# A change to a kernel

A Trainium2 kernel in raw Bass. Each change is traced through the code before it is run; then its result is given, and at the end why.

## The kernel

This version passes the check below. Parts that the changes do not touch are left out, as marked.

~~~python
from contextlib import ExitStack
import concourse.bass as bass
from concourse import mybir
F32 = mybir.dt.float32
F16 = mybir.dt.float16
BF16 = mybir.dt.bfloat16
ALU = mybir.AluOpType
ACT = mybir.ActivationFunctionType
AX = mybir.AxisListType
P = 128
IMG = 32
T = IMG * IMG
NT = T // P
C = 384
NC_ = C // P
NH = 6
HD = 64
NPAIR = NH // 2
BANK = 512
NREL = 2 * IMG - 1
# ... lines 21 to 23 left out
FA, FB = 32, 12
# ... lines 25 to 35 left out
def slot(h):
    return (h % 2) * NPAIR + h // 2
def own(h):
    return slice(0, HD) if h % 2 == 0 else slice(HD, P)
def other(h):
    return slice(HD, P) if h % 2 == 0 else slice(0, HD)
def crows(h):
    return slice(0, HD + 1) if h % 2 == 0 else slice(0, P)
def mrow(h):
    return HD if h % 2 == 0 else 0
class Mem:
    def xin_hi(self, c, t0, t1):
        return self.xin[:, t0:t1, c * P:(c + 1) * P].bitcast(F16)[:, :, 0:P]
    def xin_lo(self, c, t0, t1):
        return self.xin[:, t0:t1, c * P:(c + 1) * P].bitcast(F16)[:, :, P:2 * P]
def allocate(nc, ctx, m):
# ... lines 52 to 57 left out
    m.bqk = sb("bqk", [P, 2 * NPAIR], F32)
    m.bv = sb("bv", [P, C], F32)
    m.bv16 = sb("bv16", [IMG + 1, C], F16)
    m.ones16 = sb("ones16", [IMG + 1, P], F16)
    m.bo = [sb(f"bo{n}", [P, C], F32) for n in range(2)]
    m.rel_hi = sb("rel_hi", [P, 2, NREL], F16)
    m.rel_lo = sb("rel_lo", [P, 2, NREL], F16)
# ... lines 65 to 82 left out
    m.qa = sb("qa", [P, NH, T], F16)
    m.qb = sb("qb", [P, NH, T], F16)
# ... lines 85 to 101 left out
    m.ps = ctx.enter_context(nc.psum_tensor("ps", [P, 8, BANK], F32))
# ... lines 103 to 111 left out
def constants(nc, ctx, m, d, stored):
# ... lines 113 to 121 left out
    for i, w in enumerate((d.wq, d.wk, d.wv)):
        pieces.append((w.rearrange("(k p) n -> p k n", p=P), m.wqkv_hi[1][:, :, i * C:(i + 1) * C], m.wqkv_lo[1][:, :, i * C:(i + 1) * C]))
    for n, w in enumerate((d.proj_w, d.wo)):
# ... lines 125 to 132 left out
    st = Stage(nc, ctx, "const", ["tables_in", "biases_in", "bias_hi", "hi_done", "lo_done", "filled", "shaped", "rel_mm", "rel_out", "rel_hi", "c1_mm",
                                  "c1_out", "c1_hi", "cp_mm", "cp_out"])
    with st as (block, tables_in, biases_in, bias_hi, hi_done, lo_done, filled, shaped, rel_mm, rel_out, rel_hi, c1_mm, c1_out, c1_hi, cp_mm, cp_out):
        @block.sync
        def _(sp):
            sp.sem_inc(stored, STORES)
            for i, r in enumerate((d.rel_h, d.rel_h, d.rel_w, d.rel_w)):
# ... lines 140 to 142 left out
            for i, (src, _, _) in enumerate(pieces):
                if i >= NS:
                    sp.wait_ge(lo_done, i - NS + 1)
                sp.dma_start(stage[i % NS], src).then_inc(loads[i % NS], 16)
        @block.scalar
        def _(act):
            act.dma_start(m.bqk[:, :], d.qkv_b[0:2 * C].rearrange("(m p) -> p m", p=P), allow_slow_non_contiguous=True).then_inc(biases_in, 16)
            for dst, src in ((m.bv, d.qkv_b[2 * C:3 * C]), (m.bo[0], d.proj_b), (m.bo[1], d.bo),
                             (m.cf2, d.c_fc_2.rearrange("a b -> (a b)")), (m.cp2, d.c_proj_2.rearrange("a b -> (a b)"))):
                act.dma_start(dst[:, :], src.partition_broadcast(P)).then_inc(biases_in, 16)
            act.dma_start(m.xin[:, :, :], d.x_tiles[0]).then_inc(biases_in, 16)
            for i, (_, hi, _) in enumerate(pieces):
                act.wait_ge(loads[i % NS], 16 * (i // NS + 1))
                nc.scalar.activation(hi, stage[i % NS], ACT.Copy).then_inc(hi_done, 1)
# ... lines 157 to 162 left out
        def _(dve):
            for i, (_, hi, lo) in enumerate(pieces):
                dve.wait_ge(hi_done, i + 1)
                nc.vector.tensor_tensor(lo, stage[i % NS], hi, ALU.subtract).then_inc(lo_done, 1)
            dve.wait_ge(rel_mm, 2)
            nc.vector.tensor_scalar(relf, m.ps[:, 0, 0:2 * NREL].rearrange("p (a b) -> p a b", a=2), 1.0 / SCALE, None, ALU.mult).then_inc(rel_out, 1)
            dve.wait_ge(rel_out, 1)
            nc.vector.tensor_copy(m.rel_hi[:, :, :], relf).then_inc(rel_hi, 1)
            dve.wait_ge(rel_hi, 1)
            nc.vector.tensor_tensor(m.rel_lo[:, :, :], relf, m.rel_hi[:, :, :], ALU.subtract)
# ... lines 173 to 181 left out
            nc.vector.tensor_copy(m.bv16[IMG:IMG + 1, :], m.bv[IMG:IMG + 1, :]).then_inc(bias_hi, 1)
            dve.wait_ge(bias_hi, 1)
            nc.vector.tensor_tensor(m.bv16[IMG:IMG + 1, :], m.bv[IMG:IMG + 1, :], m.bv16[IMG:IMG + 1, :], ALU.subtract)
# ... lines 185 to 187 left out
        def _(pool):
# ... lines 189 to 218 left out
            for base_h in (HD, 0):
                s = slice(0, NPAIR) if base_h == HD else slice(NPAIR, NH)
                kh = m.ka0[base_h:base_h + IMG, s, :].rearrange("p s (a b) -> p s a b", a=IMG)
                kw = m.ka0[base_h + IMG:base_h + 2 * IMG, s, :].rearrange("p s (a b) -> p s a b", a=IMG)
                carve(kh, ALU.not_equal, 1.0, 0, [[0, NPAIR], [-1, IMG], [0, IMG]], 1)
                carve(kw, ALU.not_equal, 1.0, 0, [[0, NPAIR], [0, IMG], [-1, IMG]], 1)
# ... lines 225 to 229 left out
        def _(pe):
            pe.wait_ge(shaped, 1)
            pe.wait_ge(tables_in, 16 * 6)
            for i in range(2):
                nc.tensor.matmul(m.ps[:, 0, i * NREL:(i + 1) * NREL], rel2[:, 2 * i:2 * i + 2, :].rearrange("p a b -> p (a b)"), anti,
                                 start=True, stop=True).then_inc(rel_mm, 1)
# ... lines 236 to 249 left out
    def at(self, name, n):
        return self.image * self.each[name] + n
# ... lines 252 to 255 left out
class Norm:
    COUNTS = dict(transposed=6, copied=6, stats=6, agg=3, mean_mm=1, mean_out=1, dev=2, dev2=1, var_mm=1, var_eps=1, rstd=1, shift=1,
                  normed=6, hi=6, lo=6)
    def __init__(self, nc, m, s):
        self.nc, self.m, self.s = nc, m, s
        self.mean_g, self.dev, self.tvar, self.veps, self.rstd, self.shift = (m.small[:, i, 0:NC_] for i in range(6))
        self.temp = [buf[:, NC_ - 1, :].bitcast(F32) for buf in (m.hT, m.lT)]
# ... lines 263 to 265 left out
    def transposes(self, pe, n, bank):
        c, hf = n // 2, n % 2
        for t in range(4 * hf, 4 * hf + 4):
            mm = self.nc.tensor.transpose(self.m.ps[:, bank, (t % 4) * P:(t % 4 + 1) * P], self.m.xin[:, t, c * P:(c + 1) * P], self.m.ident[:, :])
        return mm
# ... lines 271 to 277 left out
    def average(self, pe, bank, value):
        for i in range(NC_):
            for k in range(NC_):
                mm = self.nc.tensor.matmul(self.m.ps[:, bank, i:i + 1], self.m.group[:, k, i * P:(i + 1) * P], value(k),
                                           start=(k == 0), stop=(k == NC_ - 1))
        return mm
# ... lines 284 to 305 left out
    def normalise(self, act, n):
        c, s = n // 2, self.s
        if n == 0:
            act.wait_ge(s["shift"], s.at("shift", 1))
        if n >= 2:
            act.wait_ge(s["lo"], s.at("lo", n - 1))
        self.nc.scalar.activation(tiles(self.temp[n % 2]), self.unit(n), ACT.Identity, scale=self.rstd[:, c:c + 1],
                                  bias=self.shift[:, c:c + 1]).then_inc(s["normed"], 1)
    def high(self, act, n):
        c, hf = n // 2, n % 2
        act.wait_ge(self.s["normed"], self.s.at("normed", n + 1))
        self.nc.scalar.activation(self.m.xin_hi(c, 4 * hf, 4 * hf + 4), tiles(self.temp[n % 2]), ACT.Copy).then_inc(self.s["hi"], 1)
    def low(self, pool, n):
        c, hf = n // 2, n % 2
        half = slice(4 * hf, 4 * hf + 4)
        pool.wait_ge(self.s["hi"], self.s.at("hi", n + 1))
        self.nc.gpsimd.tensor_tensor(self.m.xin_lo(c, 4 * hf, 4 * hf + 4), tiles(self.temp[n % 2]), self.m.xin_hi(c, 4 * hf, 4 * hf + 4),
                                     ALU.subtract).then_inc(self.s["lo"], 1)
def first_image(nc, ctx, m, norm, qkv):
    s = norm.s
    with nc.Block() as block:
        @block.tensor
        def _(pe):
            for n in range(2 * NC_):
                norm.transposes(pe, n, n).then_inc(s["transposed"], 1)
            norm.means(pe, 6).then_inc(s["mean_mm"], 1)
            norm.variances(pe, 7).then_inc(s["var_mm"], 1)
            pe.wait_ge(s["lo"], s.at("lo", 2 * NC_))
            for i in range(2 * NPAIR):
                qkv.pair_products(pe, i)
        @block.scalar
        def _(act):
            for n in range(2 * NC_):
                act.wait_ge(s["transposed"], s.at("transposed", n + 1))
                norm.copy(act, n, n)
            for n in range(2 * NC_):
                norm.normalise(act, n)
                norm.high(act, n)
            for i in range(2 * NPAIR):
                qkv.pair_high(act, i)
        @block.vector
        def _(dve):
            for n in range(2 * NC_):
                dve.wait_ge(s["copied"], s.at("copied", n + 1))
                norm.stats(dve, n, n).then_inc(s["stats"], 1)
                if n % 2 == 1:
                    dve.wait_ge(s["stats"], s.at("stats", n + 1))
                    norm.aggregate(dve, n // 2)
            dve.wait_ge(s["mean_mm"], s.at("mean_mm", 1))
            norm.mean_out(dve, 6).then_inc(s["mean_out"], 1)
            dve.wait_ge(s["mean_out"], s.at("mean_out", 1))
            norm.deviations(dve)
            dve.wait_ge(s["var_mm"], s.at("var_mm", 1))
            norm.eps(dve, 7).then_inc(s["var_eps"], 1)
            norm.shifts(dve)
            for i in range(2 * NPAIR):
                qkv.pair_low(dve, i)
        @block.gpsimd
        def _(pool):
            pool.wait_ge(s["var_eps"], s.at("var_eps", 1))
            norm.root(pool)
# ... lines 367 to 373 stand in the diff
        self.ka = m.ka0 if layer == 0 else m.qb
        self.order = (0, 1, 2, 3, 4, 5) if layer == 0 else (0, 3, 1, 4, 2, 5)
        self.bank = (6, 4, 2, 4, 2, 4) if layer == 0 else (0, 2, 4, 6, 0, 2)
        self.before = (0, 0, 0, 4, 6, 8) if layer == 0 else (0, 0, 0, 0, 2, 4)
    def high(self, k, t0, t1):
        return self.m.xin_hi(k, t0, t1) if self.layer == 0 else self.m.hT[:, k, t0 * P:t1 * P]
    def low(self, k, t0, t1):
        return self.m.xin_lo(k, t0, t1) if self.layer == 0 else self.m.lT[:, k, t0 * P:t1 * P]
    def out2(self, i):
        return flat(self.m.ps[:, self.bank[i]:self.bank[i] + 2, :])
    def pair_products(self, pe, i, input_ready=None, part=(0, 2 * 3 * NC_)):
        nc, m, s = self.nc, self.m, self.s
        if self.before[i] and part[0] == 0:
            pe.wait_ge(s["lo"], s.at("lo", self.before[i]))
        steps = [(w, x, k) for k in range(NC_) for w, x in ((self.wh, self.high), (self.wh, self.low), (self.wl, self.high))]
        if input_ready is None:
            order = [(n, j) for n in range(len(steps)) for j in range(2)]
        else:
            order = [(n, j) for j in range(2) for n in range(len(steps))]
        for n, j in order[part[0]:part[1]]:
            w, x, k = steps[n]
            if input_ready is not None and n % 3 == 0:
                input_ready(pe, j, k)
            mm = nc.tensor.matmul(m.ps[:, self.bank[i] + j, :], w[:, k, self.order[i] * P:(self.order[i] + 1) * P], x(k, 4 * j, 4 * j + 4),
                                  start=(n == 0), stop=(n == len(steps) - 1))
        if part[1] == len(order):
            mm.then_inc(s["mm"], 1)
    def fill(self, pe, begin, end):
        each = 2 * 3 * NC_
        for i in range(begin // each, (end - 1) // each + 1):
            self.pair_products(pe, i, part=(max(begin - i * each, 0), min(end - i * each, each)))
    def pair_high(self, act, i, heads=(0, 1)):
        nc, m, s = self.nc, self.m, self.s
        act.wait_ge(s["mm"], s.at("mm", i + 1))
        f = self.order[i]
        for e in heads:
            h = 2 * (f % NPAIR) + e
            dst = m.qa if f < NPAIR else self.ka
            if self.layer == 0:
                nc.scalar.activation(dst[own(h), slot(h), :], self.out2(i)[own(h), :], ACT.Identity, bias=m.bqk[own(h), f:f + 1]).then_inc(s["hi"], 1)
            else:
                nc.scalar.activation(dst[own(h), slot(h), :], self.out2(i)[own(h), :], ACT.Copy).then_inc(s["hi"], 1)
    def pair_low(self, dve, i, heads=(0, 1)):
        nc, m, s, layer = self.nc, self.m, self.s, self.layer
        f = self.order[i]
        for e in heads:
            h = 2 * (f % NPAIR) + e
            is_q = f < NPAIR
            src = m.qa if is_q else self.ka
            if layer == 0:
                dst = m.qb[own(h), slot(h), :] if is_q else m.kc[own(h), slot(h), :]
            else:
                dst = m.qa[other(h), slot(h), :] if is_q else m.kc[own(h), slot(h), :]
            dve.wait_ge(s["hi"], s.at("hi", 2 * i + e + 1))
            if layer == 0:
                last = nc.vector.scalar_tensor_tensor(dst, self.out2(i)[own(h), :], m.bqk[own(h), f:f + 1], src[own(h), slot(h), :],
                                                      ALU.add, ALU.subtract)
            else:
                last = nc.vector.tensor_tensor(dst, self.out2(i)[own(h), :], src[own(h), slot(h), :], ALU.subtract)
            if is_q:
                last = nc.vector.tensor_copy(m.qc[own(h), slot(h), :], src[own(h), slot(h), :])
            elif layer == 1:
                last = nc.vector.tensor_copy(self.ka[other(h), slot(h), :], src[own(h), slot(h), :])
# ... lines 437 to 471 stand in the diff
        self.nc.scalar.activation(dst, src, ACT.Copy).then_inc(self.s["rel_hi"], 1)
    def rel_low(self, dve, r):
        dve.wait_ge(self.s["rel_hi"], self.s.at("rel_hi", r + 1))
        src, hi = self.rel_views(r, self.m.qa)
        _, lo = self.rel_views(r, self.m.qb)
        self.nc.vector.tensor_tensor(lo, src, hi, ALU.subtract).then_inc(self.s["rel_lo"], 1)
    def v_products(self, pe, t):
        nc, m, s = self.nc, self.m, self.s
        if t == 0 and self.layer == 1:
            pe.wait_ge(s["lo"], s.at("lo", 8))
        if t >= 2:
            pe.wait_ge(s["v32"], s.at("v32", t - 1))
        steps = [(x, w, k) for k in range(NC_) for x, w in ((self.high, self.wh), (self.high, self.wl), (self.low, self.wh))]
        for n, (x, w, k) in enumerate(steps):
            mm = nc.tensor.matmul(m.ps[:, 6 + t % 2, 0:C], flat_tile(x(k, t, t + 1)), w[:, k, 2 * C:3 * C],
                                  start=(n == 0), stop=(self.layer == 1 and n == len(steps) - 1))
        if self.layer == 0:
            mm = nc.tensor.matmul(m.ps[:, 6 + t % 2, 0:C], m.ones16[:, :], m.bv16[:, :], start=False, stop=True)
        mm.then_inc(s["v_mm"], 1)
    def v_high(self, act, t):
        nc, m, s = self.nc, self.m, self.s
        act.wait_ge(s["v_mm"], s.at("v_mm", t + 1))
        nc.scalar.activation(m.v[:, t, :, 0:HD], m.ps[:, 6 + t % 2, 0:C].rearrange("p (h d) -> p h d", d=HD), ACT.Copy)
        nc.scalar.activation(m.o[:, t, :], m.ps[:, 6 + t % 2, 0:C], ACT.Copy).then_inc(s["v32"], 1)
    def v_low(self, pool, t):
        pool.wait_ge(self.s["v32"], self.s.at("v32", t + 1))
        self.nc.gpsimd.tensor_tensor(self.m.v[:, t, :, HD + 1:VW], self.m.o[:, t, :].rearrange("p (h d) -> p h d", d=HD), self.m.v[:, t, :, 0:HD],
                                     ALU.subtract).then_inc(self.s["v_lo"], 1)
def flat_tile(ap):
    return ap if len(ap.shape) == 2 else ap.rearrange("p t q -> p (t q)")
class Attention:
    COUNTS = (dict(scores=48, exp=48, hi_act=24, hi_pool=24, pl_dve=24, pl_pool=24, pv=48, use=116, free=116, combined=6, nm=6, row=96, recip=12,
                   out=12, ot_hi=6),
              dict(scores=36, exp=36, hi_act=18, hi_pool=18, pl_dve=18, pl_pool=18, pv=36, use=84, free=84, combined=6, nm=6, row=96, recip=12,
                   out=12, ot_hi=6))
    def __init__(self, nc, m, layer, s, proj, norm=None, next_in=None):
        self.nc, self.m, self.layer, self.s, self.proj, self.norm_, self.next_in = nc, m, layer, s, proj, norm, next_in
        self.ka = m.ka0 if layer == 0 else m.qb
        self.causal = layer == 1
        if self.causal:
            self.groups = [(hf, kt, max(hf * BANK, kt * P)) for hf in range(2) for kt in range(0, 4 * (hf + 1), 2)]
            self.tiles = [(qt, kh, min(BANK, (qt + 1) * P - kh * BANK)) for qt in range(NT) for kh in range(2) if (qt + 1) * P > kh * BANK]
            self.both = slice(4, NT)
        else:
            self.groups = [(hf, kt, hf * BANK) for hf in range(2) for kt in range(0, NT, 2)]
            self.tiles = [(qt, kh, BANK) for qt in range(NT) for kh in range(2)]
            self.both = slice(0, NT)
        G = self.NG = len(self.groups)
        self.NTL = len(self.tiles)
        self.N = NH * G
        self.last_of_half = {g for g in range(G) if g == G - 1 or self.groups[g + 1][0] != self.groups[g][0]}
        self.prologue = [("max", 0, n) for n in range(self.NTL)]
        steps = [[] for _ in range(self.N)]
        if self.causal:
            self.prologue += [("max", 1, n) for n in range(self.NTL)]
            self.prologue.insert(self.NTL + ROW_AFTER, ("row", 0))
            ends = [0, 0] + [h * G - ROW_LEAD for h in range(2, NH)]
        else:
            ends = [0] + [h * G - ROW_LEAD for h in range(1, NH)]
            steps[0].append(("row", 0))
        for h in range(1, NH):
            begin, end = ends[h - 1], ends[h]
            if end > begin:
                for n in range(self.NTL):
                    steps[begin + n * (end - begin) // self.NTL].append(("max", h, n))
            steps[end].append(("row", h))
        for c in range(NC_ - 1):
            for hf in range(2):
                steps[(2 * c + 2) * G + LAG + 1 + hf].append(("ot", c, hf))
        self.norm_at = {}
        if norm is not None:
            for n in range(2 * NC_):
                steps[NORM_STEPS[0] + 2 * n].append(("unit", n))
            steps[NORM_STEPS[1]].append(("mean",))
            steps[NORM_STEPS[1] + 2].append(("variance",))
            self.norm_at = {NORM_STEPS[2] + 2 * n: n for n in range(2 * NC_)}
        for st in steps:
            st.sort(key=lambda u: (u != ("row", 0), u[0] != "max"))
        self.beside_v = (0, 0, 0, 2, 8, 14, 20, 25, len(self.prologue)) if self.causal else (0, 0, 0, 0, 0, 0, 6, len(self.prologue))
        self.uses_at = steps
        self.tail = [("ot", NC_ - 1, hf) for hf in range(2)]
        self.index = {}
        for u in self.prologue + [u for st in steps for u in st] + self.tail:
            self.index[u] = len(self.index)
        assert norm is None and not self.causal or self.COUNTS[layer]["use"] == len(self.index) and self.COUNTS[layer]["scores"] == self.N
        ahead = (4, 5, 0, 1, 2, 3) if self.causal else (4, 5, 0, 1)
        self.banks = [ahead[r % len(ahead)] if r < len(self.prologue) else 4 + r % 2 for r in range(len(self.index))]
        self.last_use = [max((q for q in range(r) if self.banks[q] == self.banks[r]), default=None) for r in range(len(self.index))]
        self.scores_after = [max((q for q, bank in enumerate(self.banks) if bank in (2 * i, 2 * i + 1)), default=None) for i in range(2)]
    def even(self, i):
        return i % 2 == 0
    def wait_hi(self, eng, i):
        name = "hi_act" if self.even(i) else "hi_pool"
        eng.wait_ge(self.s[name], self.s.at(name, i // 2 + 1))
    def wait_lo(self, eng, i):
        name = "pl_pool" if self.even(i) else "pl_dve"
        eng.wait_ge(self.s[name], self.s.at(name, i // 2 + 1))
    def cols(self, i):
        hf, _, q0 = self.groups[i % self.NG]
        return (hf + 1) * BANK - q0
    def prologue_part(self, t):
        return self.prologue[self.beside_v[t]:self.beside_v[t + 1]]
    def early(self, i):
        return [u for u in self.uses_at[i][:2] if u[0] == "max" or u == ("row", 0)]
    def late(self, i):
        return self.uses_at[i][len(self.early(i)):]
    def bank(self, u):
        return self.banks[self.index[u]]
    def use(self, pe, u):
        nc, m, s, r = self.nc, self.m, self.s, self.index[u]
        if self.last_use[r] is not None:
            pe.wait_ge(s["free"], s.at("free", self.last_use[r] + 1))
        bank = self.bank(u)
        if u[0] == "max":
            _, h, n = u
            qt, kh, w = self.tiles[n]
            sl = slot(h)
            diag = self.causal and (qt + 1) * P - kh * BANK <= BANK
            if diag:
                nc.tensor.matmul(m.ps[:, bank, w - P:w], m.identb[:, :], m.mask_qk[:, :], start=True, stop=False, skip_group_check=True)
            mm = nc.tensor.matmul(m.ps[:, bank, 0:w], m.qa[:, sl, qt * P:(qt + 1) * P], self.ka[:, sl, kh * BANK:kh * BANK + w],
                                  start=not diag, stop=True, skip_group_check=True)
        elif u[0] == "row":
            _, h = u
            pe.wait_ge(s["nm"], s.at("nm", h + 1))
            mm = nc.tensor.transpose(m.ps[0:NT, bank, 0:P // 2].bitcast(F16), m.nm[:, h % 2, :], m.ident16[:, :])
        elif u[0] == "unit":
            if u[1] == 0:
                pe.wait_ge(self.next_in, 16 * self.norm_.s.image)
            mm = self.norm_.transposes(pe, u[1], bank)
        elif u[0] == "mean":
            mm = self.norm_.means(pe, bank)
        elif u[0] == "variance":
            mm = self.norm_.variances(pe, bank)
        else:
            _, c, hf = u
            pe.wait_ge(s["out"], s.at("out", 4 * c + 3 + hf))
            for t in range(4 * hf, 4 * hf + 4):
                mm = nc.tensor.transpose(m.ps[:, bank, (t % 4) * P:(t % 4 + 1) * P], m.o[:, t, c * P:(c + 1) * P], m.ident[:, :])
        mm.then_inc(s["use"], 1)
    def score_tiles(self, pe, i):
        nc, m, s = self.nc, self.m, self.s
        h, g = i // self.NG, i % self.NG
        hf, kt0, q0 = self.groups[g]
        w = self.cols(i)
        sl = slot(h)
        if i >= 2:
            pe.wait_ge(s["exp"], s.at("exp", i - 1))
        elif self.scores_after[i] is not None:
            pe.wait_ge(s["free"], s.at("free", self.scores_after[i] + 1))
        q = slice(q0, q0 + w)
        outs = [m.ps[:, 2 * (i % 2) + j, 0:w] for j in range(2)]
        keys = [slice((kt0 + j) * P, (kt0 + j + 1) * P) for j in range(2)]
        for j in range(2):
            nc.tensor.matmul(outs[j], self.ka[:, sl, keys[j]], m.qa[:, sl, q], start=True, stop=False)
            if self.layer == 0:
                nc.tensor.matmul(outs[j], self.ka[:, sl, keys[j]], m.qb[:, sl, q], start=False, stop=False)
            d0 = (kt0 + j) * P - q0
            if self.causal and 0 <= d0 < w:
                nc.tensor.matmul(outs[j][:, d0:d0 + P], m.identb[:, :], m.mask_kq[:, :], start=False, stop=False, skip_group_check=True)
        if g == 0:
            pe.wait_ge(s["row"], s.at("row", 16 * (h + 1)))
        for j in range(2):
            mm = nc.tensor.matmul(outs[j], m.kc[crows(h), sl, keys[j]], m.qc[crows(h), sl, q], start=False, stop=True)
        mm.then_inc(s["scores"], 1)
    def weighted_values(self, pe, i):
# ... lines 638 to 642 left out
        if i == 0:
            pe.wait_ge(self.proj.s["v_lo"], self.proj.s.at("v_lo", NT))
# ... lines 645 to 649 left out
        for j in range(2):
            kt = kt0 + j
            for qt in range(q0 // P, 4 * (hf + 1)):
                if self.causal and qt < kt:
# ... lines 654 to 660 left out
        for n, (c0, w, e, v) in enumerate(work):
            mm = nc.tensor.matmul(m.ps[:, 6 + half % 2, c0:c0 + w], e, v, start=(first and n == 0),
                                  stop=(g in self.last_of_half and n == len(work) - 1), skip_group_check=True)
        mm.then_inc(s["pv"], 1)
# ... lines 665 to 695 left out
    def scalar(self, act):
# ... lines 697 to 714 left out
        if self.norm_at:
            act.wait_ge(self.norm_.s["lo"], self.norm_.s.at("lo", 2 * NC_))
        for u in self.tail:
            self.ot_high(act, u)
    def release(self, dve, u):
        nc, m, s, r = self.nc, self.m, self.s, self.index[u]
        bank = self.bank(u)
# ... lines 722 to 750 left out
        else:
            _, c, hf = u
            dve.wait_ge(s["ot_hi"], s.at("ot_hi", 2 * c + hf + 1))
            half = slice(hf * BANK, (hf + 1) * BANK)
            nc.vector.tensor_tensor(m.lT[:, c, half], m.ps[:, bank, :], m.hT[:, c, half], ALU.subtract).then_inc(s["free"], 1)
    def combine(self, dve, h):
        nc, m, s, both = self.nc, self.m, self.s, self.both
# ... lines 758 to 767 left out
    def normalise(self, dve, i):
# ... lines 769 to 774 left out
        if half == 0:
            dve.wait_ge(self.proj.s["v_lo"], self.proj.s.at("v_lo", NT))
# ... lines 777 to 816 left out
class OutProjection:
    BANKS = (0, 1, 2, 3, 6, 7, 0, 1)
    COUNTS = dict(biased=8, mm=8, added=8, stats=8, mv=8, eps=2, rstd=2, shift=2, normed=8)
# ... lines 820 to 825 left out
    def bias_tiles(self, pool, i):
        if i == 3:
            pool.wait_ge(self.x_in, 16 * (self.s.image + 1))
        if i % 4 == 3 and i // 4 < NT:
            self.bias(pool, slice(i // 4, i // 4 + 1))
    def products(self, pe, t, channels):
        nc, m, a = self.nc, self.m, self.attn
        steps = [(x, w, k) for k in channels for x, w in ((m.hT, m.wo_hi[self.layer]), (m.hT, m.wo_lo[self.layer]), (m.lT, m.wo_hi[self.layer]))]
        if channels[0] == 0:
# ... lines 835 to 839 left out
            else:
                pe.wait_ge(self.s["added"], self.s.at("added", t - 5))
        if channels[-1] == NC_ - 1:
            a.outputs_ready(pe, NC_ - 1, t // 4)
        for n, (x, w, k) in enumerate(steps):
            mm = nc.tensor.matmul(m.ps[:, self.BANKS[t], 0:C], x[:, k, t * P:(t + 1) * P], w[:, k, :],
                                  start=(channels[0] == 0 and n == 0), stop=(channels[-1] == NC_ - 1 and n == len(steps) - 1))
        if channels[-1] == NC_ - 1:
            mm.then_inc(self.s["mm"], 1)
# ... lines 849 to 856 left out
    def add(self, dve, t):
# ... lines 858 to 860 left out
        dve.wait_ge(s["mm"], s.at("mm", t + 1))
        nc.vector.tensor_tensor(m.x[:, t, :], m.ps[:, self.BANKS[t], 0:C], m.x[:, t, :], ALU.add).then_inc(s["added"], 1)
    def statistics(self, dve, t):
        dve.wait_ge(self.s["added"], self.s.at("added", t + 1))
# ... lines 865 to 868 left out
    def eps(self, dve, hf):
        dve.wait_ge(self.s["mv"], self.s.at("mv", 4 * (hf + 1)))
        t = slice(4 * hf, 4 * hf + 4)
        self.nc.vector.tensor_scalar(self.m.ln[:, 0, t], self.m.mv[:, t, 1], 1e-5, None, ALU.add).then_inc(self.s["eps"], 1)
    def root(self, pool, hf):
        t = slice(4 * hf, 4 * hf + 4)
        pool.wait_ge(self.s["eps"], self.s.at("eps", hf + 1))
        self.nc.gpsimd.tensor_tensor(self.m.ln[:, 1, t], self.m.ln[:, 0, t], self.m.minus_half[:, t], ALU.pow).then_inc(self.s["rstd"], 1)
    def shift(self, dve, hf):
        t = slice(4 * hf, 4 * hf + 4)
# ... lines 879 to 900 left out
class LayerNorm:
    BANKS = ((4, 5, 2), (3, 6, 7))
    COUNTS = dict(transposed=6, hi=6, lo=6)
    def __init__(self, nc, m, s, proj):
        self.nc, self.m, self.s, self.proj = nc, m, s, proj
    def tensor(self, pe, hf):
        m = self.m
        for c in range(NC_):
            if hf == 0 and c == 2:
                pe.wait_ge(self.proj.s["added"], self.proj.s.at("added", 3))
            for t in range(4 * hf, 4 * hf + 4):
                pe.wait_ge(self.proj.s["normed"], self.proj.s.at("normed", t + 1))
                mm = self.nc.tensor.transpose(m.ps[:, self.BANKS[hf][c], (t % 4) * P:(t % 4 + 1) * P], m.o[:, t, c * P:(c + 1) * P], m.ident[:, :])
            mm.then_inc(self.s["transposed"], 1)
    def high(self, act, hf, c):
        act.wait_ge(self.s["transposed"], self.s.at("transposed", 3 * hf + c + 1))
        self.nc.scalar.activation(self.m.hT[:, c, hf * BANK:(hf + 1) * BANK], self.m.ps[:, self.BANKS[hf][c], :], ACT.Copy).then_inc(self.s["hi"], 1)
# ... lines 918 to 926 left out
    def low(self, dve, hf, c):
        half = slice(hf * BANK, (hf + 1) * BANK)
        dve.wait_ge(self.s["hi"], self.s.at("hi", 3 * hf + c + 1))
        self.nc.vector.tensor_tensor(self.m.lT[:, c, half], self.m.ps[:, self.BANKS[hf][c], :], self.m.hT[:, c, half], ALU.subtract).then_inc(self.s["lo"], 1)
# ... lines 931 to 934 left out
    def ready(self, pe, j, k):
        pe.wait_ge(self.s["lo"], self.s.at("lo", 3 * j + k + 1))
class FeedForward:
    NHID = RING
    PAIRS = NF // 2
    BANKS = (6, 6, 6, 6, 0, 1, 0, 1)
    COUNTS = dict(scaled=8, summed=8, offset=2, x2=8, x2_t=2, x2_hi=4, x2_lo=2, up=12, act=12, each=12, o2=2, spread=8, added=8)
# ... lines 942 to 947 left out
    def scale(self, pool, t):
        pool.wait_ge(self.proj.s["added"], self.proj.s.at("added", t + 1))
# ... lines 950 to 954 left out
    def norm(self, dve, hf):
        nc, m, s = self.nc, self.m, self.s
        half = slice(4 * hf, 4 * hf + 4)
# ... lines 958 to 980 left out
    def x2_transposes(self, pe, hf):
        for t in range(4 * hf, 4 * hf + 4):
            pe.wait_ge(self.s["x2"], self.s.at("x2", t + 1))
            mm = self.nc.tensor.transpose(self.m.ps[0:FA, hf, (t % 4) * P:(t % 4 + 1) * P], self.x2[:, t, :], self.m.ident[:, :])
        mm.then_inc(self.s["x2_t"], 1)
    def x2_high(self, act, hf):
        half = slice(hf * BANK, (hf + 1) * BANK)
# ... lines 988 to 990 left out
    def x2_low(self, dve, hf):
        half = slice(hf * BANK, (hf + 1) * BANK)
        dve.wait_ge(self.s["x2_hi"], self.s.at("x2_hi", 2 * (hf + 1)))
        self.nc.vector.tensor_tensor(self.stack[FA:2 * FA, half], self.m.ps[0:FA, hf, :], self.stack[0:FA, half], ALU.subtract).then_inc(self.s["x2_lo"], 1)
    def up(self, pe, i):
# ... lines 996 to 1001 left out
        for j in range(2):
            mm = self.nc.tensor.matmul(m.ps[:, j, :], m.c1[:, (f + j) * P:(f + j + 1) * P], self.stack[:, hf * BANK:(hf + 1) * BANK],
                                       start=True, stop=True)
        mm.then_inc(s["up"], 1)
# ... lines 1006 to 1010 left out
    def down(self, pe, i):
# ... lines 1012 to 1014 left out
        for j in range(2):
            q = (f + j) % 4
            mm = self.nc.tensor.matmul(m.ps[q * FA:(q + 1) * FA, 6 + hf, :], m.cp[:, f + j, :], m.p32[:, i % self.NHID, j, :],
                                       start=(f + j < 4), stop=(f + j >= NF - 4), skip_group_check=True)
        mm.then_inc(s["each"], 1)
    def o2_out(self, dve, hf):
        dve.wait_ge(self.s["each"], self.s.at("each", self.PAIRS * (hf + 1)))
        self.nc.vector.tensor_copy(self.o2[:, hf * BANK:(hf + 1) * BANK], self.m.ps[:, 6 + hf, :]).then_inc(self.s["o2"], 1)
    def spread(self, pe, t):
        if t % 4 == 0:
            pe.wait_ge(self.s["o2"], self.s.at("o2", t // 4 + 1))
        if t in (1, 2, 3):
            pe.wait_ge(self.s["added"], self.s.at("added", t))
        elif t in (4, 5):
            pe.wait_ge(self.s["act"], self.s.at("act", 2 * self.PAIRS))
        elif t >= 6:
            pe.wait_ge(self.s["added"], self.s.at("added", t - 1))
        self.nc.tensor.matmul(self.m.ps[:, self.BANKS[t], 0:C], self.o2[:, t * P:(t + 1) * P], self.m.spread[:, :], start=True, stop=True).then_inc(self.s["spread"], 1)
    def add(self, dve, t):
        dve.wait_ge(self.s["spread"], self.s.at("spread", t + 1))
        self.nc.vector.tensor_tensor(self.m.x[:, t, :], self.m.ps[:, self.BANKS[t], 0:C], self.m.x[:, t, :], ALU.add).then_inc(self.s["added"], 1)
    def store(self, sp, out_ap, stored):
        for hf in range(2):
            t = slice(4 * hf, 4 * hf + 4)
            sp.wait_ge(self.s["added"], self.s.at("added", 4 * (hf + 1)))
            sp.dma_start(out_ap[:, t, :], self.m.x[:, t, :]).then_inc(stored, 16)
class Dram:
    pass
class Image:
    pass
def build(nc, x, qkv_w, qkv_b, proj_w, proj_b, rel_h, rel_w, wq, wk, wv, wo, bo, c_fc_1, c_fc_2, c_proj_1, c_proj_2, out):
    d = Dram()
    d.qkv_w, d.qkv_b, d.proj_w, d.proj_b, d.rel_h, d.rel_w = qkv_w, qkv_b, proj_w, proj_b, rel_h, rel_w
    d.wq, d.wk, d.wv, d.wo, d.bo = wq, wk, wv, wo, bo
    d.c_fc_1, d.c_fc_2, d.c_proj_1, d.c_proj_2 = c_fc_1, c_fc_2, c_proj_1, c_proj_2
    images = x.shape[0]
    d.x_tiles = x.rearrange("b h w c -> b (h w) c").rearrange("b (t p) c -> b p t c", p=P)
    out_tiles = out.rearrange("b h w c -> b (h w) c").rearrange("b (t p) c -> b p t c", p=P)
    with ExitStack() as ctx:
        m = Mem()
        allocate(nc, ctx, m)
        stored = ctx.enter_context(nc.semaphore("stored"))
        constants(nc, ctx, m, d, stored)
        x_in = ctx.enter_context(nc.semaphore("x_in"))
        next_in = ctx.enter_context(nc.semaphore("next_in"))
        norm_s = Counters(nc, ctx, "gn", **Norm.COUNTS)
        qkv0_s, qkv1_s = (Counters(nc, ctx, f"qkv{n}", **Projections.COUNTS[n]) for n in range(2))
        attn0_s, attn1_s = (Counters(nc, ctx, f"attn{n}", **Attention.COUNTS[n]) for n in range(2))
        proj0_s, proj1_s = (Counters(nc, ctx, f"proj{n}", **OutProjection.COUNTS) for n in range(2))
        ln_s = Counters(nc, ctx, "ln", **LayerNorm.COUNTS)
        ff_s = Counters(nc, ctx, "ff", **FeedForward.COUNTS)
        work = []
        for b in range(images):
            w = Image()
            w.norm = Norm(nc, m, norm_s.of(b))
            w.qkv0 = Projections(nc, m, 0, qkv0_s.of(b))
            work.append(w)
        for b, w in enumerate(work):
            w.next = work[b + 1] if b + 1 < images else None
            w.attn0 = Attention(nc, m, 0, attn0_s.of(b), w.qkv0, w.next.norm if w.next else None, next_in)
            w.proj0 = OutProjection(nc, m, 0, proj0_s.of(b), w.attn0, x_in)
            w.ln = LayerNorm(nc, m, ln_s.of(b), w.proj0)
            w.qkv1 = Projections(nc, m, 1, qkv1_s.of(b))
            w.attn1 = Attention(nc, m, 1, attn1_s.of(b), w.qkv1)
# ... lines 1079 to 1087 stand in the diff
        HIGHS = (0, 1, 4, 5, 7, 8, 10, 11)
        SPREADS = (7, 8, 9, 10)
        def tensor(pe, w, before):
            qkv0, attn0, proj0, ln, qkv1, attn1, proj1, ff = w.qkv0, w.attn0, w.proj0, w.ln, w.qkv1, w.attn1, w.proj1, w.ff
            for t in range(NT - 1):
                qkv0.v_products(pe, t)
                for n in WITH_V[t]:
                    if n == 0:
                        pe.wait_ge(qkv0.s["lo"], qkv0.s.at("lo", 2 * PAIRS))
                    if before and n < 2:
# ... lines 1098 to 1104 stand in the diff
                qkv0.v_products(pe, NT - 1)
                pe.wait_ge(qkv0.s["rel_lo"], qkv0.s.at("rel_lo", RELS))
            attn0.tensor(pe, proj0.between(pe), beside_row)
            proj0.rest(pe)
            ln.tensor(pe, 0)
            qkv1.pair_products(pe, 0, ln.ready, (0, EACH // 2))
            ln.tensor(pe, 1)
            qkv1.pair_products(pe, 1, ln.ready, (0, EACH // 2))
            for i in range(2):
                qkv1.pair_products(pe, i, ln.ready, (EACH // 2, EACH))
            for i in range(2, PAIRS):
                qkv1.pair_products(pe, i)
            for t in range(NT):
                qkv1.v_products(pe, t)
                if t == 3:
                    pe.wait_ge(qkv1.s["lo"], qkv1.s.at("lo", 2 * PAIRS))
                for u in attn1.prologue_part(t):
                    attn1.use(pe, u)
            attn1.tensor(pe, proj1.between(pe))
            proj1.rest(pe)
            if w.next:
                norm, after = w.next.norm, w.next.qkv0
                pe.wait_ge(norm.s["lo"], norm.s.at("lo", 2 * NC_))
                pe.wait_ge(proj1.s["added"], proj1.s.at("added", 6))
                after.pair_products(pe, 0)
                after.pair_products(pe, 1)
            pe.wait_ge(proj1.s["added"], proj1.s.at("added", NT))
            ff.x2_transposes(pe, 0)
            ff.x2_transposes(pe, 1)
            if w.next:
                after.pair_products(pe, 2)
            for i in range(2 * ff.PAIRS + 1):
                if i < 2 * ff.PAIRS:
                    ff.up(pe, i)
                if i == 1 and w.next:
                    pe.wait_ge(after.s["lo"], after.s.at("lo", 2))
                if i >= 1:
                    ff.down(pe, i - 1)
                if i < 2 * ff.PAIRS and FILL[i] and w.next:
                    after.fill(pe, 3 * EACH + sum(FILL[:i]), 3 * EACH + sum(FILL[:i + 1]))
                if i in SPREADS:
                    ff.spread(pe, SPREADS.index(i))
            for t in range(4, NT):
                ff.spread(pe, t)
        def scalar(act, w):
            qkv0, attn0, ln, qkv1, attn1, ff = w.qkv0, w.attn0, w.ln, w.qkv1, w.attn1, w.ff
            for t in range(NT):
                qkv0.v_high(act, t)
                for n in WITH_V[t]:
                    for r in range(4 * n, 4 * n + 4):
                        qkv0.rel_high(act, r)
            attn0.scalar(act)
            ln.scalar(act)
            for i in range(PAIRS):
                qkv1.pair_high(act, i)
            for t in range(NT):
                qkv1.v_high(act, t)
            attn1.scalar(act)
            if w.next:
                w.next.qkv0.pair_high(act, 0)
            ff.x2_high(act, 0)
            ff.x2_high(act, 1)
            if w.next:
                w.next.qkv0.pair_high(act, 1)
            for i in range(2 * ff.PAIRS):
                ff.gelu(act, i)
                if i in HIGHS and w.next:
                    n = HIGHS.index(i)
# ... lines 1173 to 1184 stand in the diff
            ln.vector(dve)
            for i in range(PAIRS):
                qkv1.pair_low(dve, i)
            for u in attn1.prologue:
                attn1.release(dve, u)
            attn1.vector(dve)
            ff.input(dve)
            def low(i, heads=(0, 1)):
                if w.next:
                    w.next.qkv0.pair_low(dve, i, heads)
            low(0)
            ff.x2_low(dve, 0)
            ff.x2_low(dve, 1)
            for i in range(1, 4):
                low(i)
            ff.o2_out(dve, 0)
            for t in range(4):
                ff.add(dve, t)
                if t in (1, 2):
                    low(4, (t - 1,))
            low(5, (0,))
            ff.o2_out(dve, 1)
            ff.add(dve, 4)
            ff.add(dve, 5)
            low(5, (1,))
            ff.add(dve, 6)
            ff.add(dve, 7)
        def gpsimd(pool, w):
            qkv0, attn0, proj0, qkv1, attn1, proj1, ff = w.qkv0, w.attn0, w.proj0, w.qkv1, w.attn1, w.proj1, w.ff
            for t in range(NT):
                qkv0.v_low(pool, t)
            attn0.gpsimd(pool, proj0.bias_tiles)
            proj0.gpsimd(pool)
            pool.wait_ge(proj0.s["normed"], proj0.s.at("normed", NT))
            proj1.bias(pool, slice(0, NT))
            for t in range(NT):
                qkv1.v_low(pool, t)
            attn1.gpsimd(pool, None)
            for t in range(NT):
                ff.scale(pool, t)
                if t == 4:
                    proj1.root(pool, 0)
            proj1.root(pool, 1)
        def sync(sp, b, w):
            sp.wait_ge(stored, (b + 1) * STORES)
            sp.dma_start(m.x[:, :, :], d.x_tiles[b]).then_inc(x_in, 16)
            w.attn0.row_in(sp, 0)
            if w.next:
                sp.wait_ge(w.qkv0.s["v_mm"], w.qkv0.s.at("v_mm", NT))
                sp.dma_start(m.xin[:, :, :], d.x_tiles[b + 1]).then_inc(next_in, 16)
            for h in range(1, NH):
                w.attn0.row_in(sp, h)
            for h in range(NH):
                w.attn1.row_in(sp, h)
            w.ff.store(sp, out_tiles[b], stored)
        with nc.Block() as block:
            @block.tensor
            def _(pe):
                for b, w in enumerate(work):
                    tensor(pe, w, work[b - 1] if b else None)
# ... lines 1245 to 1257 left out
            def _(sp):
                for b, w in enumerate(work):
# ... lines 1260 to 1278 left out
~~~

## The check

Each version is built for the chip and then run in the instruction-level simulator with its race detector on. The run must end, and the outputs must be finite and agree with the reference within bounds. A version can fail by a data race, a semaphore race, a deadlock, NaN or inf, wrong values, a read of memory that it has not written, or a refusal by the build. The simulator fills memory that was never written with NaN and refuses most reads of bytes that still belong to an earlier tile.

## Change 1, to the kernel above

~~~diff
--- before.py
+++ after.py
@@ -367,7 +367,7 @@
             for n in range(2 * NC_):
                 norm.low(pool, n)
 class Projections:
-    COUNTS = (dict(mm=6, hi=12, lo=12, rel_mm=8, rel_hi=32, rel_lo=32, v_mm=8, v32=8, v_lo=8), dict(mm=6, hi=12, lo=12, v_mm=8, v32=8, v_lo=8))
+    COUNTS = (dict(mm=6, hi=12, lo=12, rel_mm=4, rel_hi=16, rel_lo=16, v_mm=8, v32=8, v_lo=8), dict(mm=6, hi=12, lo=12, v_mm=8, v32=8, v_lo=8))
     def __init__(self, nc, m, layer, s):
         self.nc, self.m, self.layer, self.s = nc, m, layer, s
         self.wh, self.wl = m.wqkv_hi[layer], m.wqkv_lo[layer]
@@ -437,35 +437,32 @@
             last.then_inc(s["lo"], 1)
     def rel_base(self, parity, axis):
         return (HD if parity == 0 else 0) + IMG * axis
+    def rel_out(self, n):
+        return self.m.ps[:, 2 * (n % 2):2 * (n % 2) + 2, :].rearrange("p k (i c) -> p (k i) c", c=P)[:, :, 0:NPAIR * IMG]
     def rel_products(self, pe, n):
         nc, m, s = self.nc, self.m, self.s
-        if n >= 4:
-            pe.wait_ge(s["rel_lo"], s.at("rel_lo", 4 * (n - 3)))
-        for i in range(4):
-            pos = 4 * n + i
-            for axis in range(2):
-                for parity in range(2):
+        if n >= 2:
+            pe.wait_ge(s["rel_lo"], s.at("rel_lo", 4 * (n - 1)))
+        for i in range(8):
+            pos = 8 * n + i
+            t0 = IMG - 1 - pos
+            for k, (r, q) in enumerate(((m.rel_hi, m.qa), (m.rel_hi, m.qb), (m.rel_lo, m.qa))):
+                for parity, axis in ((0, 0), (1, 1), (0, 1), (1, 0)):
                     rows = own(parity)
                     b = self.rel_base(parity, axis)
-                    o = m.ps[b:b + IMG, n % 4, i * NPAIR * IMG:(i + 1) * NPAIR * IMG].rearrange("p (s w) -> p s w", s=NPAIR)
-                    sl = slice(parity * NPAIR, (parity + 1) * NPAIR)
-                    def queries(buf):
-                        full = buf[rows, sl, :].rearrange("p s (h w) -> p s h w", h=IMG)
-                        return full[:, :, pos, :] if axis == 0 else full[:, :, :, pos]
-                    t0 = IMG - 1 - pos
-                    steps = ((m.rel_hi, m.qa), (m.rel_hi, m.qb), (m.rel_lo, m.qa))
-                    for k, (r, q) in enumerate(steps):
-                        mm = nc.tensor.matmul(o, r[rows, axis, t0:t0 + IMG], queries(q), start=(k == 0), stop=(k == len(steps) - 1))
+                    o = self.rel_out(n)[b:b + IMG, i, :].rearrange("p (s w) -> p s w", s=NPAIR)
+                    full = q[rows, parity * NPAIR:(parity + 1) * NPAIR, :].rearrange("p s (h w) -> p s h w", h=IMG)
+                    mm = nc.tensor.matmul(o, r[rows, axis, t0:t0 + IMG], full[:, :, pos, :] if axis == 0 else full[:, :, :, pos],
+                                          start=(k == 0), stop=(k == 2), skip_group_check=True)
         mm.then_inc(s["rel_mm"], 1)
     def rel_views(self, r, buf):
-        m, n = self.m, r // 4
-        parity, axis = r // 2 % 2, r % 2
+        n, parity, axis = r // 4, r // 2 % 2, r % 2
         b = self.rel_base(parity, axis)
-        src = m.ps[b:b + IMG, n % 4, 0:4 * NPAIR * IMG].rearrange("p (i s w) -> p s i w", i=4, s=NPAIR)
+        src = self.rel_out(n)[b:b + IMG, :, :].rearrange("p i (s w) -> p i s w", s=NPAIR)
         full = buf[b:b + IMG, parity * NPAIR:(parity + 1) * NPAIR, :].rearrange("p s (h w) -> p s h w", h=IMG)
         if axis == 0:
-            return src, full[:, :, 4 * n:4 * n + 4, :]
-        return src, full[:, :, :, 4 * n:4 * n + 4].rearrange("p s h i -> p s i h")
+            return src.rearrange("p i s w -> p s i w"), full[:, :, 8 * n:8 * n + 8, :]
+        return src.rearrange("p i s h -> p s h i"), full[:, :, :, 8 * n:8 * n + 8]
     def rel_high(self, act, r):
         act.wait_ge(self.s["rel_mm"], self.s.at("rel_mm", r // 4 + 1))
         src, dst = self.rel_views(r, self.m.qa)
@@ -1079,9 +1076,9 @@
             w.proj1 = OutProjection(nc, m, 1, proj1_s.of(b), w.attn1)
             w.ff = FeedForward(nc, m, ff_s.of(b), w.proj1)
         first_image(nc, ctx, m, work[0].norm, work[0].qkv0)
-        WITH_V = ((0,), (1,), (2, 3), (4, 5), (6, 7), (), (), ())
-        REL_ORDER = list(range(24)) + [24, 25, 28, 29, 26, 27, 30, 31]
-        RELS = IMG
+        WITH_V = ((0,), (1,), (2,), (3,), (), (), (), ())
+        REL_ORDER = list(range(16))
+        RELS = 16
         PAIRS = 2 * NPAIR
         EACH = 6 * NC_
         FILL = (0, 6, 6, 6, 6, 6, 6, 6, 6, 6, 0, 0)
@@ -1098,7 +1095,7 @@
                         pe.wait_ge(before.ff.s["added"], before.ff.s.at("added", NT - 1 + n))
                     qkv0.rel_products(pe, n)
                 if t == 5:
-                    pe.wait_ge(qkv0.s["rel_lo"], qkv0.s.at("rel_lo", RELS - 4))
+                    pe.wait_ge(qkv0.s["rel_lo"], qkv0.s.at("rel_lo", RELS - 2))
                 for u in attn0.prologue_part(t):
                     attn0.use(pe, u)
             def beside_row():
@@ -1173,12 +1170,12 @@
                     w.next.qkv0.pair_high(act, 2 + n // 2, (n % 2,))
         def vector(dve, w):
             qkv0, attn0, proj0, ln, qkv1, attn1, ff = w.qkv0, w.attn0, w.proj0, w.ln, w.qkv1, w.attn1, w.ff
-            for r in REL_ORDER[:-4]:
+            for r in REL_ORDER[:-2]:
                 qkv0.rel_low(dve, r)
             for u in attn0.prologue:
                 attn0.release(dve, u)
             def after_row():
-                for r in REL_ORDER[-4:]:
+                for r in REL_ORDER[-2:]:
                     qkv0.rel_low(dve, r)
             attn0.vector(dve, after_row)
             proj0.vector(dve)
~~~

### Trace

1. The hunks, in order.
- `COUNTS` of layer 0: `rel_mm` 8 to 4, `rel_hi` and `rel_lo` 32 to 16.
- New `rel_out(n)`: banks `2*(n%2)` and the next one as eight 128-column slots, 96 columns used.
- `rel_products`: eight positions a batch instead of four, two banks instead of bank `n % 4`, the reuse wait at `n >= 2`, and the `k` loop outside the (parity, axis) loop.
- `rel_views`: the source comes from `rel_out(n)` and covers eight positions.
- `WITH_V`, `REL_ORDER`, `RELS`: four batches over `t` = 0 to 3, 16 readings.
- Tensor queue at `t == 5`: waits for `RELS - 2`.
- Vector queue: 14 `rel_low` before the prologue, two in `after_row`.

2. Counts. `rel_products` increments `rel_mm` once per batch, for n = 0 to 3, giving 4. `rel_high` runs `4n` to `4n + 3`, giving 16, and `rel_low` runs over `REL_ORDER`, 14 + 2 = 16. `at` uses `image * each + n`, and each count equals its increments, so later images keep the right base.

3. Shapes. `ps` is [128, 8, 512]. Two banks split by c = 128 give k step 512 and i step 128; 4 * 128 = 512, so `(k i)` merges to eight slots. Slot i lies in bank `2*(n%2) + i//4`, at column `128*(i%4)`; a 96-column output ends at 480 at most, inside one bank. For axis 0 the source is [32, 3, 8, 32] against `full[:, :, 8n:8n+8, :]`. For axis 1, `p i s h -> p s h i` gives [32, 3, 32, 8] against the last-dimension slice. Both match. Positions run 0 to 31; n = 3, i = 7 gives pos 31 and t0 = 0, while pos 0 gives t0 = 31 and an end of 63 = `NREL`. Columns 96 to 127 of a slot are never read.

4. Do the interleaved groups destroy each other's sums? At fixed i, k = 0 opens four groups in one bank, at b = 64 for (0,0), 32 for (1,1), 96 for (0,1) and 0 for (1,0). The Trainium skill's PSUM page says a first matmul clears written bits over the bank times the quadrants it writes, and that groups in different quadrants are independent. Each group has its own quadrant here. The next position in the same bank starts after `k == 2`, so its clear strikes only completed sums and leaves their data. The accumulation survives.
Two row tiles appear, but parity 0 writes only partitions 64 to 127 and parity 1 only 0 to 63. No quadrant of a bank gets writes from both row tiles, which is the measured collision case.

5. Reuse inside one image. Batch 2 rewrites banks 0 and 1 and waits for `rel_lo` 4, the four readings of batch 0. Batch 3 rewrites 2 and 3 and waits for 8. `rel_low` r waits for `rel_high` r + 1, so the scalar reading of each quadrant precedes it as well. ScalarE reading r + 1 beside VectorE reading r touches a different quadrant. These waits cover the pairs.

6. Queue order. PE issues v 0, batch 0, v 1, batch 1, v 2, batch 2, v 3, batch 3. ScalarE issues `v_high` and four `rel_high` in the same order. v 2 needs `v32` 1, which precedes batch 0's readings; v 3 needs 2. Batch 2 needs `rel_lo` 4, from batch 0 only. At t = 5 the wait is 14, and VectorE issues exactly 14 `rel_low` before the prologue releases, so no cycle is visible.

7. Is the prologue safe after 14? Readings 14 and 15 are n = 3, parity 1, in banks 2 and 3. The prologue banks are `(4, 5, 0, 1)`, and its keys and queries are those of head 0, slot 0, parity 0. Readings 12 and 13 are the last parity 0 ones. Banks 0 and 1 last held batch 2, readings 8 to 11. All are covered by 14. The scores of head 0 need banks 2 and 3; `beside_row` waits for `RELS`, but its place inside `attn0.tensor` is left out.

8. What used banks 0 to 3 before batches 0 and 1? For the first image, the norm and pair products come first. `n == 0` waits for `lo` at `2 * PAIRS` = 12, so every pair's reading has ended.
For a later image the previous feed-forward ends with `BANKS = (6, 6, 6, 6, 0, 1, 0, 1)`: spread 6 writes bank 0 and spread 7 writes bank 1. `add(dve, t)` reads `m.ps[:, self.BANKS[t], 0:C]` and increments `added`.
The guard is unchanged: `if before and n < 2:` followed by a wait on `before.ff` for `NT - 1 + n`. Batch 0 waits for 7, meaning adds 0 to 6, and batch 1 for 8. That fitted batch 0 in bank 0 and batch 1 in bank 1. Now batch 0 covers banks 0 and 1: i = 0 to 3 in bank 0, i = 4 to 7 in bank 1. Add 7, reading bank 1, is the eighth increment and is not awaited before i = 4 writes bank 1.

9. Does another wait order add 7 before batch 0? VectorE ends an image with `low(5, (1,))`, `ff.add(dve, 6)`, `ff.add(dve, 7)`. The twelfth `lo` comes from `low(5, (1,))`, ahead of both adds, so the wait for 12 does not cover add 7. On PE, spread 7 is followed by `v_products(0)` of the next image, which has no wait in layer 0 at t = 0 and uses bank 6; then batch 0 follows. Batch 0 has no `rel_lo` wait, since n < 2. The 8-count wait comes only at n = 1, after batch 0 was issued. Forty-eight matmuls into bank 0 come first, which may leave time for add 7, but passage of time is no ordering.
The overlap is in every quadrant of bank 1: add 7 reads all 128 partitions and columns 0 to 383, and slots 4 to 6 of batch 0 lie in columns 0 to 351. The PSUM page also calls a TensorE write beside a VectorE read of one bank and quadrant a collision.

10. Condition: this needs two images. `images = x.shape[0]` is not given as a number, but the program carries `w.next`, `next_in` and `before` for it. With one image no fault was found.

11. Forecast. The arithmetic, views, accumulation groups and counts hold. The missing order between add 7 of one image and batch 0 of the next, both in bank 1, exists on every schedule with more than one image. Finite wrong values are less likely than the race report, because add 7 would often finish in time. A data race in PSUM bank 1 is expected first.

Verdict before the run: it fails with a data race (chance of passing: 7 in 100).

### Result

The version failed with a data race.

~~~text
PsumBankConflict: PSUM bank conflict (core 0): PE WRITE(ps) and the earlier DVE READ(ps) both use PSUM bank 1, partitions 64-95, and nothing orders them: the earlier instruction is DVE instruction #523 and engine PE is only synchronized with DVE instructions through #522.
Prior Instruction I-40176 : DVE TensorTensor wait:S[ff_spread]>=8 out=[dt.float32@x_set+2688:[[3072, 128], [1, 384]]] in=[dt.float32@ps_set+512:[[4096, 128], [1, 384]], dt.float32@x_set+2688:[[3072, 128], [1, 384]]] op=AluOpType.add  update:S[ff_added]++1
Current Instruction I-4907 :  PE Matmult out=[dt.float32@ps_set+262656:[[4096, 32], [1, 96]]] in=[dt.float16@qa_set+128:[[6144, 64], [1024, 3], [1, 32]], dt.float16@rel_hi_set+27:[[126, 64], [1, 32]]] start_tensor_calc=True stop_tensor_calc=False tile_size=(64, 32) tile_position=(0, 64) 
~~~

## Trying a fix

Step 9 found this fault. DVE #523, waiting for `ff_spread` 8, is `add(dve, 7)`; PE is synchronized through #522, add 6. Current output offset 262656 = 64 * 4096 + 512, partition 64 of bank 1; `rel_hi` offset 27 gives `pos` 4, so batch 0. Batch 0 must wait for `NT` adds.

~~~diff
--- before.py
+++ after.py
@@ -1093,5 +1093,5 @@
                         pe.wait_ge(qkv0.s["lo"], qkv0.s.at("lo", 2 * PAIRS))
                     if before and n < 2:
-                        pe.wait_ge(before.ff.s["added"], before.ff.s.at("added", NT - 1 + n))
+                        pe.wait_ge(before.ff.s["added"], before.ff.s.at("added", NT))
                     qkv0.rel_products(pe, n)
                 if t == 5:
~~~

Batch 0 now waits for all eight adds, including the reader of bank 1. Spread 7 is already issued on PE, and add 7 needs nothing later from PE, so no cycle arises. Counts stay unchanged, and the wait at batch 1 is merely repeated. The remaining risk is a second fault around banks 2 and 3 near `beside_row`, whose call site is left out; the earlier version likely relied on the same placement. A pass is expected. Chance of passing: 88 in 100.

The patched version passed the check.

The pass confirms that the wait for eight adds ends the bank 1 race; it was not run on a chip. The patch cures the fault. "Batch 0 must wait for `NT` adds" is too strong: slots 0 to 3 lie in bank 0 and need seven, so the wait could stand before `i == 4`. The remark on `beside_row` guessed at left-out lines. No other printed place needs mending.

## Why change 1 failed

Where waits on readers give the order, they must count the last reader of each bank before the batch's first write to that bank. The rule comes from the two threshold waits and the banks of the last adds. Before the change, batch 0 used bank 0 alone, and batch 1 in bank 1 waited for 8.

The PSUM page makes a real overlap a `PSUM_COLLISION` on trn2. Whether the 48 matmuls before the write leave the add time to finish is uncertain; not run.

The trace in hindsight. The forecast was right. Steps 8 and 9 decided it.

The result settles the doubt of step 10: an earlier image existed. Step 7 left the place of `beside_row` to left-out lines; the patched version passed with that place unchanged. Step 4 closed the two row tiles on the measured bank and quadrant case; AWS's guide, quoted on the PSUM page, forbids different row tiles one bank at the same time. The patched version still writes one bank from both row tiles, with the four groups of a position interleaved, and the simulator did not object; on a chip that is not run.

To carry over. When the PSUM banks that a batch writes change, recompute every reuse wait whose threshold was fitted to the old banks, including the one against the previous image's last readers. Each bank's last reader must be ordered before the batch's first write to that bank.
